# A change to a kernel

A Trainium2 kernel in raw Bass. Each change is traced through the code before it is run; then its result is given, and at the end why.

## The inputs

The reference program's inputs, by name, type and shape:

~~~text
x: float32 [2048, 256]
adj: float32 [2048, 2048]
L0_gnn_wq0: float32 [256, 256]
L0_gnn_bq0: float32 [256]
L0_gnn_wk0: float32 [256, 256]
L0_gnn_bk0: float32 [256]
L0_gnn_wv0: float32 [256, 256]
L0_gnn_bv0: float32 [256]
L0_gnn_wres: float32 [256, 256]
L0_gnn_bres: float32 [256]
L0_gnn_wq1: float32 [256, 256]
L0_gnn_bq1: float32 [256]
L0_gnn_wk1: float32 [256, 256]
L0_gnn_bk1: float32 [256]
L0_gnn_wv1: float32 [256, 256]
L0_gnn_bv1: float32 [256]
~~~

## The kernel

This version passes the check below. Lines that stand in the diff are not repeated here, as marked.

~~~python
from contextlib import ExitStack
import concourse.bass as bass
from concourse import mybir
from concourse.alu_op_type import AluOpType as ALU
F32 = mybir.dt.float32
F32R = mybir.dt.float32r
ACT = mybir.ActivationFunctionType
AX = mybir.AxisListType
P = 128
N = 2048
D = 256
CC = D // P
TILES = N // P
PAIRS = TILES // 2
PAIR = 2 * P
BANK = 512
ROUNDS = N // BANK
BLOCKS = BANK // P
LAYERS = 2
# ... lines 20 to 27 stand in the diff
            return ctx.enter_context(nc.sbuf_tensor(name, shape, dt))
        def sem(name):
            return ctx.enter_context(nc.semaphore(name))
        x_t = sb("x_t", [P, CC, N])
        q_all = sb("q_all", [P, CC, N])
        k_hl = sb("k_hl", [P, 2, CC, N], F32R)
        v_hl = sb("v_hl", [P, 2, TILES * D], F32R)
# ... lines 35 to 42 stand in the diff
        y = sb("y", [P, 2, D])
        y_norm = sb("y_norm", [P, 2, D])
        b_col = sb("b_col", [P, LAYERS, 2, CC])
        bq_scaled = sb("bq_scaled", [P, LAYERS, CC])
        b_row = sb("b_row", [P, 3, D])
        chunk_max = sb("chunk_max", [P, 2, ROUNDS])
        neg_max = sb("neg_max", [P, 2])
        row_sum = sb("row_sum", [P, 2])
        inv_sum = sb("inv_sum", [P, 2])
        stats = sb("stats", [P, 2, 6])
        mean_var = sb("mean_var", [P, 2, 2])
        var_eps = sb("var_eps", [P, 2])
# ... lines 55 to 68 stand in the diff
        bq_done = sem("bq_done")
        x_loaded = [sem(f"x_loaded{i}") for i in range(2)]
        x_hi_done, x_lo_done = sem("x_hi_done"), sem("x_lo_done")
        q_made, k_made, v_made, r_made = (sem(f"{n}_made") for n in "qkvr")
        q_kept, k_hi_kept = sem("q_kept"), sem("k_hi_kept")
        k_lo_kept, v_summed, r_kept = sem("k_lo_kept"), sem("v_summed"), sem("r_kept")
        v_hi_kept, v_lo_kept = sem("v_hi_kept"), sem("v_lo_kept")
        q_hi_ready, q_lo_ready = sem("q_hi_ready"), sem("q_lo_ready")
        scored = sem("scored")
        chunk_maxed, maxed = sem("chunk_maxed"), sem("maxed")
        exped = sem("exped")
        inverted = sem("inverted")
        adj_loaded = [sem(f"adj_loaded{i}") for i in range(2)]
        combined = sem("combined")
        turned = sem("turned")
        mix_hi, mix_lo = sem("mix_hi"), sem("mix_lo")
        mixed = sem("mixed")
        y_ready = sem("y_ready")
        x1_kept = sem("x1_kept")
        x1_turned = sem("x1_turned")
        x1T_kept = sem("x1T_kept")
        row_loaded = [sem(f"row_loaded{i}") for i in range(2)]
        x_added = sem("x_added")
        stats_made, moments_made = sem("stats_made"), sem("moments_made")
        eps_added, std_made = sem("eps_added"), sem("std_made")
        consts_made = sem("consts_made")
# ... lines 95 to 157 stand in the diff
            def norm_step(t, par):
                pool.wait_ge(y_ready, t + (TILES + 1))
                if isinstance(t, int):
                    pool.wait_ge(row_loaded[par], DMA * (t // 2 + 1))
                else:
                    pool.wait_ge(row_loaded[par], (t + (2 - par)) * (DMA // 2))
                pool.tensor_tensor(y[:, par], y[:, par], x_row[:, par], ALU.add).then_inc(x_added, 1)
                pool.wait_ge(moments_made, t + 1)
                pool.tensor_tensor(var_eps[:, par:par + 1], mean_var[:, par, 1:2], eps[:], ALU.add)\
                    .then_inc(eps_added, 1)
# ... lines 168 to 178 stand in the diff
                    norm_step(i * 2 + par, par)
        @block.scalar
        def _(act):
            act.dma_start(b_col[:], cols).then_inc(b_loaded, DMA)
# ... lines 183 to 233 stand in the diff
                    act.wait_ge(scored, (n - 1) * ROUNDS)
                nc.scalar.activation(q_hl[:, par, 0], q_all[:, :, bass.ds(t * P, P)], ACT.Copy)\
                    .then_inc(q_hi_ready, 1)
            def mix_hi_round(layer, t, par, j):
                n = t + layer * TILES
                act.wait_ge(turned, n * ROUNDS + (j + 1))
                if not isinstance(t, int) or n >= 2:
                    if j == 0:
                        act.wait_ge(mixed, n - 1)
# ... lines 243 to 248 stand in the diff
                    if not isinstance(t, int) or t - 3 >= 2:
                        act.wait_ge(x_added, t - 4)
                    act.dma_start(x_row[:, 1 - par], x[bass.ds((t - 3) * P, P), :])\
# ... lines 252 to 266 stand in the diff
                    mix_hi_round(layer, t - 1, 1 - par, 1)
                if layer == 0 and on["third"]:
                    act.wait_ge(x1_turned, t - 2)
                    nc.scalar.activation(x_t[:, :, bass.ds((t - 3) * P, P)],
                                         x1T_ps.rearrange("p (c a) -> p c a", c=CC), ACT.Copy)\
                        .then_inc(x1T_kept, 1)
# ... lines 273 to 299 stand in the diff
            for par in range(2):
# ... lines 301 to 355 stand in the diff
                nc.vector.tensor_tensor(q_hl[:, par, 1], q_all[:, :, bass.ds(t * P, P)],
                                        q_hl[:, par, 0].bitcast(F32), ALU.subtract).then_inc(q_lo_ready, 1)
            def max_chunk(n, par, j):
                dve.wait_ge(scored, n * ROUNDS + (j + 1))
                nc.vector.reduce_max(chunk_max[:, par, j:j + 1], scores_ps[:, j, :], AX.X)\
                    .then_inc(chunk_maxed, 1)
            def invert(n, par):
                dve.wait_ge(exped, n + 1)
                nc.vector.reciprocal(inv_sum[:, par:par + 1], row_sum[:, par:par + 1]).then_inc(inverted, 1)
            def combine(n, par, j):
                if j == 0:
                    dve.wait_ge(inverted, n + 1)
                    if isinstance(n, int):
                        dve.wait_ge(adj_loaded[par], DMA * (n // 2 + 1))
# ... lines 370 to 377 stand in the diff
                                        turned_ps[:, j % 2, :].rearrange("p (k a) -> p k a", a=P),
                                        mixT[:, par, 0, BLOCKS * j:BLOCKS * (j + 1), :].bitcast(F32),
                                        ALU.subtract).then_inc(mix_lo, 1)
            def add_residual(layer, t, par):
                n = t + layer * TILES
                dve.wait_ge(mixed, n + 1)
                if layer == 0 and (not isinstance(t, int) or t >= 2):
                    dve.wait_ge(x1_kept, t - 1)
                    dve.wait_ge(x1_turned, t - 1)
                if layer == 1 and (not isinstance(t, int) or t >= 2):
                    dve.wait_ge(normed, t - 1)
                nc.vector.scalar_tensor_tensor(y[:, par], mixed_ps, 0.0, x1[:, bass.ds(t * D, D)],
                                               ALU.max, ALU.add).then_inc(y_ready, 1)
            def statistics(t, par):
                dve.wait_ge(x_added, t + 1)
                nc.vector.bn_stats(stats[:, par], y[:, par]).then_inc(stats_made, 1)
            def moments(t, par):
                nc.vector.bn_aggr(mean_var[:, par], stats[:, par]).then_inc(moments_made, 1)
            def normalize(t, par):
                dve.wait_ge(std_made, t + 1)
                if isinstance(t, int):
                    if t >= 2:
                        dve.wait_ge(stored[par], DMA * (t // 2))
                else:
                    dve.wait_ge(stored[par], (t - par) * (DMA // 2))
                nc.vector.tensor_scalar(y_norm[:, par], y[:, par], mean_var[:, par, 0:1],
                                        inv_std[:, par:par + 1], ALU.subtract, ALU.mult).then_inc(normed, 1)
            def step(layer, t, par, on):
                n = t + layer * TILES
                for j in range(ROUNDS):
                    if on["previous"] and j < 2:
                        combine(n - 1, 1 - par, 2 + j)
                    if on["third"] and j == 2:
                        add_residual(layer, t - 3, 1 - par)
                    if on["tile"]:
                        max_chunk(n, par, j)
                if on["tile"]:
# ... lines 415 to 420 stand in the diff
                    statistics(t - 3, 1 - par)
                    dve.wait_ge(stats_made, t - 2)
                if on["previous"]:
# ... lines 424 to 429 stand in the diff
                if on["previous"]:
                    mix_lo_round(n - 1, 1 - par, 2)
                if on["tile"]:
# ... lines 433 to 497 stand in the diff
                    for i, (a, b) in enumerate(PARTS):
                        for cc in range(CC):
                            ins = nc.tensor.matmul(scores_ps[:, j, :], q_hl[:, par, a, cc, :],
                                                   k_hl[:, b, cc, j * BANK:(j + 1) * BANK],
                                                   start=(i == 0 and cc == 0), stop=(i == 2 and cc == CC - 1))
# ... lines 503 to 517 stand in the diff
                    for i, (a, b) in enumerate(PARTS):
                        ins = nc.tensor.matmul(mixed_ps, mixT[:, par, a, bt, :],
                                               v_hl[:, b, bt * D:(bt + 1) * D],
                                               start=(bt == 0 and i == 0), stop=(bt == TILES - 1 and i == 2))
                if j == ROUNDS - 1:
                    ins.then_inc(mixed, 1)
            def turn_x1(t, par):
                pe.wait_ge(y_ready, t + 1)
                if not isinstance(t, int) or t >= 1:
                    pe.wait_ge(x1T_kept, t)
                for cc in range(CC):
                    ins = nc.tensor.transpose(x1T_ps[:, cc * P:(cc + 1) * P],
                                              y[:, par, cc * P:(cc + 1) * P], ident[:])
                ins.then_inc(x1_turned, 1)
            def step(layer, t, par, on):
# ... lines 533 to 538 stand in the diff
                    if on["previous"]:
# ... lines 540 to 559 stand in the diff
    import concourse.bacc as bacc
    from concourse.bass_utils import run_bass_kernel_spmd
    nc = bacc.Bacc("TRN2", target_bir_lowering=False, num_devices=1)
    arrays = {}
    def dram(name, a):
        a = np.ascontiguousarray(a)
        arrays[name] = a
        return nc.dram_tensor(name, a.shape, mybir.dt.from_np(a.dtype), kind="ExternalInput").ap()
    w = {k[len("L0_gnn_"):]: np.asarray(v) for k, v in inputs.items() if k.startswith("L0_gnn_")}
    x = np.asarray(inputs["x"])
    x_ap = dram("x_rows", x)
# ... lines 571 to 577 stand in the diff
    ident = dram("identity", np.eye(P, dtype=np.float32))
    out = nc.dram_tensor("out", (N, D), F32, kind="ExternalOutput").ap()
    two_layer_attention(nc, x_ap, xT_ap, adj_ap, weights, cols, rows, ident, out)
    return run_bass_kernel_spmd(nc, [arrays], core_ids=[0]).results[0]["out"]
~~~

## The check

Each version is built for the chip and then run in the instruction-level simulator with its race detector on. The run must end, and the outputs must be finite and agree with the reference within bounds. A version can fail by a data race, a semaphore race, a deadlock, NaN or inf, wrong values, a read of memory that it has not written, or a refusal by the build. The simulator fills memory that was never written with NaN and refuses most reads of bytes that still belong to an earlier tile. The race detector takes semaphore waits and drains, with what follows from them, as order. Queue order serves between TensorE's matmuls and transposes, except in the row-tile case below; on another engine it does not order a compute instruction's write after an earlier compute instruction's read, whatever the distance. It also counts as data races, when nothing orders them, two engines on one PSUM bank and 32-partition quadrant, reads included; two matmuls from different row tiles of one tiling mode into one bank and quadrant; and two Pool instructions in which different Q7 cores both read or both write the same 16 partitions, the cores being counted from each operand's start partition. A wait on an engine's compute instruction covers its earlier compute instructions. Most reads of SBUF or PSUM bytes last written under another tensor's name are refused, padding included.

## Change 1, to the kernel above

~~~diff
--- before.py
+++ after.py
@@ -20,8 +20,10 @@
 DMA = 16
 EPS = 1e-5
 Q_SCALE = D ** -0.5
+NEXT_WEIGHTS = {3: 0, 4: 1, 5: 2}
+NEXT_EARLY = {TILES: (0, 1), TILES + 1: (2,), TILES + 2: (3, 4, 5, 6, 7)}
 PARTS = ((0, 0), (1, 0), (0, 1))
-WQ, WK, WV, WRES = range(4)
+WK, WQ, WV, WRES = range(4)
 def two_layer_attention(nc, x, xT, adj, weights, cols, rows, ident_in, out):
     with ExitStack() as ctx:
         def sb(name, shape, dt=F32):
@@ -35,8 +37,9 @@
         x1 = sb("x1", [P, TILES * D])
         w_hl = sb("w_hl", [P, 2, 4, CC, D], F32R)
         mixT = sb("mixT", [P, 2, 2, TILES, P], F32R)
-        probs = sb("probs", [P, 2, N])
-        adj_sb = sb("adj_sb", [P, 2, N])
+        x_hl = sb("x_hl", [P, 2, 2, CC, PAIR], F32R)
+        probs = sb("probs", [P, N])
+        mix = sb("mix", [P, 2, N])
         ident = sb("ident", [P, P])
         q_hl = sb("q_hl", [P, 2, 2, CC, P], F32R)
         x_row = sb("x_row", [P, 2, D])
@@ -55,14 +58,18 @@
         inv_std = sb("inv_std", [P, 2])
         minus_half = sb("minus_half", [P, 1])
         eps = sb("eps", [P, 1])
-        x_hl = mixT[:, :, :, 0:2 * CC, :].rearrange("p s h (c t) a -> p s h c (t a)", c=CC)
-        v_sum = probs[:, 0, 0:2 * PAIR * 2].rearrange("p (s n) -> p s n", s=2)
-        w_raw = probs[:, 1, :].rearrange("p (w c n) -> p w c n", w=4, c=CC)
+        v_sum = [y, y_norm]
+        w_raw = [[mix[:, 1, w * CC * D:(w + 1) * CC * D].rearrange("p (c n) -> p c n", c=CC) for w in range(4)],
+                 [x_row[:], y_norm[:], x_row[:]]]
         psum = ctx.enter_context(nc.psum_tensor("psum", [P, 8, BANK], F32))
         scores_ps = psum[:, 0:ROUNDS, :]
         turned_ps = psum[:, ROUNDS:ROUNDS + 2, :]
         mixed_ps = psum[:, 6, 0:D]
         x1T_ps = psum[:, 7, 0:D]
+        def early_ps(which, par):
+            return psum[:, 2 * par + which, :]
+        def late_ps(which, par):
+            return psum[:, 4 + 2 * par + which, :]
         w_loaded = [sem(f"w_loaded{i}") for i in range(4)]
         b_loaded = sem("b_loaded")
         w_hi_done, w_lo_done = sem("w_hi_done"), sem("w_lo_done")
@@ -95,63 +102,67 @@
         normed = sem("normed")
         stored = [sem(f"stored{i}") for i in range(2)]
         block = ctx.enter_context(nc.Block())
-        def over_pairs(eng, body):
-            with eng.Fori(0, PAIRS // 2) as i:
+        def on(t):
+            return {"tile": t < TILES, "previous": 1 <= t <= TILES,
+                    "second": 2 <= t <= TILES + 1, "third": 3 <= t <= TILES + 2,
+                    "next": 1 <= t < TILES - 1}
+        def over_steps(eng, step):
+            for t in range(6):
+                step(t, t % 2, on(t))
+            with eng.Fori(3, TILES // 2 - 1) as i:
                 for par in range(2):
-                    body(i * 2 + par, par)
-        def over_steps(eng, step):
-            def on(t):
-                return {"tile": t < TILES, "previous": 1 <= t <= TILES,
-                        "second": 2 <= t <= TILES + 1, "third": 3 <= t <= TILES + 2,
-                        "next": t + 1 < TILES}
-            for t in range(4):
-                step(t, t % 2, on(t))
-            with eng.Fori(2, TILES // 2 - 1) as i:
-                for par in range(2):
-                    step(i * 2 + par, par, on(4))
+                    step(i * 2 + par, par, on(6))
             for t in range(TILES - 2, TILES + 3):
                 step(t, t % 2, on(t))
         @block.sync
         def _(sp):
-            for w in range(4):
-                sp.dma_start(w_raw[:, w], weights[0][w].rearrange("(c p) n -> p c n", p=P))\
+            xT_v = xT.rearrange("(c p) n -> p c n", p=P)
+            def load_weight(layer, w):
+                sp.dma_start(w_raw[layer][w], weights[layer][w].rearrange("(c p) n -> p c n", p=P))\
                     .then_inc(w_loaded[w], DMA)
-                if w == 0:
-                    sp.dma_start(x_t[:, :, 0:PAIR], xT.rearrange("(c p) n -> p c n", p=P)[:, :, 0:PAIR])\
-                        .then_inc(x_loaded[0], DMA)
-            xT_v = xT.rearrange("(c p) n -> p c n", p=P)
+            def load_adj(layer, t):
+                if layer or t:
+                    sp.wait_ge(turned, (layer * TILES + t - 1) * ROUNDS) if layer else sp.wait_ge(w_lo_done, 4)
+                sp.dma_start(mix[:, t], adj[t * P:(t + 1) * P, :]).then_inc(adj_loaded[t], DMA)
+            load_weight(0, WK)
+            sp.dma_start(x_t[:, :, 0:PAIR], xT_v[:, :, 0:PAIR]).then_inc(x_loaded[0], DMA)
+            load_weight(0, WQ)
             sp.dma_start(x_t[:, :, PAIR:2 * PAIR], xT_v[:, :, PAIR:2 * PAIR]).then_inc(x_loaded[1], DMA)
+            load_weight(0, WV)
+            load_weight(0, WRES)
             with sp.Fori(1, PAIRS // 2) as i:
                 for par in range(2):
                     cols_ = bass.ds((i * 2 + par) * PAIR, PAIR)
                     sp.wait_ge(x_loaded[par], i * DMA)
                     sp.dma_start(x_t[:, :, cols_], xT_v[:, :, cols_]).then_inc(x_loaded[par], DMA)
             for layer in range(LAYERS):
-                for t in range(2):
-                    if layer:
-                        sp.wait_ge(combined, ROUNDS * (TILES + t - 1))
-                    sp.dma_start(adj_sb[:, t], adj[t * P:(t + 1) * P, :]).then_inc(adj_loaded[t], DMA)
                 if layer == 0:
-                    sp.wait_ge(w_lo_done, 4)
-                    for w in range(3):
-                        sp.dma_start(w_raw[:, w], weights[1][w].rearrange("(c p) n -> p c n", p=P))\
-                            .then_inc(w_loaded[w], DMA)
+                    load_weight(1, WK)
+                load_adj(layer, 0)
+                load_adj(layer, 1)
+                if layer == 0:
+                    sp.wait_ge(v_lo_kept, PAIRS)
+                    load_weight(1, WQ)
+                    sp.wait_ge(w_lo_done, 5)
+                    load_weight(1, WV)
                 with sp.Fori(1, TILES // 2) as i:
                     for par in range(2):
                         t = i * 2 + par
-                        sp.wait_ge(combined, (t + (layer * TILES - 1)) * ROUNDS)
-                        sp.dma_start(adj_sb[:, par], adj[bass.ds(t * P, P), :])\
+                        sp.wait_ge(turned, (t + (layer * TILES - 1)) * ROUNDS)
+                        sp.dma_start(mix[:, par], adj[bass.ds(t * P, P), :])\
                             .then_inc(adj_loaded[par], DMA)
         @block.gpsimd
         def _(pool):
             pool.memset(minus_half[:], -0.5).then_inc(consts_made, 1)
             pool.memset(eps[:], EPS).then_inc(consts_made, 1)
-            def keep_v_lo(layer, p, par):
-                m = p + layer * PAIRS
-                pool.wait_ge(v_hi_kept, m + 1)
-                at = bass.ds(p * (2 * D), 2 * D)
-                pool.tensor_tensor(v_hl[:, 1, at], v_sum[:, par], v_hl[:, 0, at].bitcast(F32),
-                                   ALU.subtract).then_inc(v_lo_kept, 1)
+            def keep_v_lo(layer):
+                with pool.Fori(0, PAIRS // 2) as i:
+                    for par in range(2):
+                        p = i * 2 + par
+                        pool.wait_ge(v_hi_kept, p + (layer * PAIRS + 1))
+                        at = bass.ds(p * (2 * D), 2 * D)
+                        pool.tensor_tensor(v_hl[:, 1, at], v_sum[par].rearrange("p h c -> p (h c)"),
+                                           v_hl[:, 0, at].bitcast(F32), ALU.subtract).then_inc(v_lo_kept, 1)
             def keep_x1(t, par):
                 pool.wait_ge(y_ready, t + 1)
                 pool.tensor_copy(x1[:, bass.ds(t * D, D)], y[:, par]).then_inc(x1_kept, 1)
@@ -168,11 +179,11 @@
                 pool.wait_ge(eps_added, t + 1)
                 pool.tensor_tensor(inv_std[:, par:par + 1], var_eps[:, par:par + 1], minus_half[:],
                                    ALU.pow).then_inc(std_made, 1)
-            over_pairs(pool, lambda p, par: keep_v_lo(0, p, par))
+            keep_v_lo(0)
             with pool.Fori(0, TILES // 2) as i:
                 for par in range(2):
                     keep_x1(i * 2 + par, par)
-            over_pairs(pool, lambda p, par: keep_v_lo(1, p, par))
+            keep_v_lo(1)
             pool.wait_ge(consts_made, 2)
             with pool.Fori(0, TILES // 2) as i:
                 for par in range(2):
@@ -183,51 +194,40 @@
             act.dma_start(ident[:], ident_in).then_inc(b_loaded, DMA)
             for i, b in enumerate(rows):
                 act.dma_start(b_row[:, i], b.partition_broadcast(P)).then_inc(b_loaded, DMA)
-            def split_weights(layer, count):
-                for w in range(count):
-                    act.wait_ge(w_loaded[w], DMA * (layer + 1))
-                    nc.scalar.activation(w_hl[:, 0, w], w_raw[:, w], ACT.Copy).then_inc(w_hi_done, 1)
-            def split_x(layer, p, par):
-                m = p + layer * PAIRS
+            def split_weight(layer, w):
+                act.wait_ge(w_loaded[w], DMA * (layer + 1))
+                nc.scalar.activation(w_hl[:, 0, w], w_raw[layer][w], ACT.Copy).then_inc(w_hi_done, 1)
+            def split_x(layer, p, late):
+                if p >= 2:
+                    act.wait_ge(v_made if late else q_made, layer * PAIRS + p - 1)
+                elif late:
+                    act.wait_ge(q_made, layer * PAIRS + PAIRS - 1 + p)
+                elif layer:
+                    act.wait_ge(v_made, layer * PAIRS)
                 if layer == 0:
-                    act.wait_ge(x_loaded[par], (p + (2 - par)) * (DMA // 2))
+                    act.wait_ge(x_loaded[p % 2], (p // 2 + 1) * DMA)
                 else:
-                    act.wait_ge(x1T_kept, p * 2 + 2)
-                if not isinstance(p, int) or m >= 2:
-                    act.wait_ge(k_made, m - 1)
-                    act.wait_ge(q_made, m - 1)
-                    act.wait_ge(v_made, m - 1)
-                    if layer == 0:
-                        act.wait_ge(r_made, m - 1)
-                nc.scalar.activation(x_hl[:, par, 0], x_t[:, :, bass.ds(p * PAIR, PAIR)], ACT.Copy)\
+                    act.wait_ge(x1T_kept, 2 * p + 2)
+                nc.scalar.activation(x_hl[:, p % 2, 0], x_t[:, :, p * PAIR:(p + 1) * PAIR], ACT.Copy)\
                     .then_inc(x_hi_done, 1)
-            def keep_projections(layer, p, par):
-                m = p + layer * PAIRS
-                at = bass.ds(p * PAIR, PAIR)
-                bank = 4 * par
+            def keep_early(layer, p):
+                m = layer * PAIRS + p
+                at = slice(p * PAIR, (p + 1) * PAIR)
                 act.wait_ge(k_made, m + 1)
                 for cc in range(CC):
-                    ins = nc.scalar.activation(k_hl[:, 0, cc, at], psum[:, bank + WK, cc * PAIR:(cc + 1) * PAIR],
+                    ins = nc.scalar.activation(k_hl[:, 0, cc, at], early_ps(WK, p % 2)[:, cc * PAIR:(cc + 1) * PAIR],
                                                ACT.Identity, bias=b_col[:, layer, 1, cc:cc + 1])
                 ins.then_inc(k_hi_kept, 1)
                 act.wait_ge(q_made, m + 1)
                 for cc in range(CC):
-                    ins = nc.scalar.activation(q_all[:, cc, at], psum[:, bank + WQ, cc * PAIR:(cc + 1) * PAIR],
+                    ins = nc.scalar.activation(q_all[:, cc, at], early_ps(WQ, p % 2)[:, cc * PAIR:(cc + 1) * PAIR],
                                                ACT.Identity, bias=bq_scaled[:, layer, cc:cc + 1], scale=Q_SCALE)
                 ins.then_inc(q_kept, 1)
-                act.wait_ge(v_summed, m + 1)
-                nc.scalar.activation(v_hl[:, 0, bass.ds(p * (2 * D), 2 * D)], v_sum[:, par], ACT.Copy)\
+            def keep_late(layer, p):
+                act.wait_ge(v_summed, layer * PAIRS + p + 1)
+                nc.scalar.activation(v_hl[:, 0, p * 2 * D:(p + 1) * 2 * D],
+                                     v_sum[p % 2].rearrange("p h c -> p (h c)"), ACT.Copy)\
                     .then_inc(v_hi_kept, 1)
-            def projections(layer):
-                split_x(layer, 0, 0)
-                split_x(layer, 1, 1)
-                keep_projections(layer, 0, 0)
-                with act.Fori(1, PAIRS // 2) as i:
-                    split_x(layer, i * 2, 0)
-                    keep_projections(layer, i * 2 - 1, 1)
-                    split_x(layer, i * 2 + 1, 1)
-                    keep_projections(layer, i * 2, 0)
-                keep_projections(layer, PAIRS - 1, 1)
             def split_q(layer, t, par):
                 n = t + layer * TILES
                 if not isinstance(t, int) or n >= 2:
@@ -243,6 +243,11 @@
                 nc.scalar.activation(mixT[:, par, 0, BLOCKS * j:BLOCKS * (j + 1), :],
                                      turned_ps[:, j % 2, :].rearrange("p (k a) -> p k a", a=P),
                                      ACT.Copy).then_inc(mix_hi, 1)
+            def late_half(layer, half):
+                for p in range(half * PAIRS // 2, (half + 1) * PAIRS // 2):
+                    keep_late(layer, p)
+                    if p + 2 < PAIRS:
+                        split_x(layer, p + 2, True)
             def step(layer, t, par, on):
                 n = t + layer * TILES
                 if layer == 1 and on["third"]:
@@ -252,15 +257,20 @@
                         .then_inc(row_loaded[1 - par], DMA)
                 if layer == 1 and (not isinstance(t, int) or t >= 4):
                     store(t - 4, par)
-                if on["previous"]:
+                first = isinstance(t, int) and t < 2
+                if on["previous"] and not first:
                     mix_hi_round(layer, t - 1, 1 - par, 0)
                 if on["tile"]:
                     act.wait_ge(maxed, n + 1)
-                    if not isinstance(t, int) or n >= 2:
-                        act.wait_ge(turned, (n - 1) * ROUNDS)
-                    nc.scalar.activation(probs[:, par], scores_ps.rearrange("p j n -> p (j n)"), ACT.Exp,
+                    if not isinstance(t, int) or n >= 1:
+                        act.wait_ge(combined, n * ROUNDS)
+                    nc.scalar.activation(probs[:], scores_ps.rearrange("p j n -> p (j n)"), ACT.Exp,
                                          bias=neg_max[:, par:par + 1], scale=1.0,
                                          accum_out=row_sum[:, par:par + 1]).then_inc(exped, 1)
+                if first:
+                    late_half(layer, t)
+                    if on["previous"]:
+                        mix_hi_round(layer, t - 1, 1 - par, 0)
                 if on["next"]:
                     split_q(layer, t + 1, 1 - par)
                 if on["previous"]:
@@ -273,27 +283,35 @@
                 if on["previous"]:
                     mix_hi_round(layer, t - 1, 1 - par, 2)
                     mix_hi_round(layer, t - 1, 1 - par, 3)
+                if layer == 0 and isinstance(t, int) and t in NEXT_WEIGHTS:
+                    split_weight(1, NEXT_WEIGHTS[t])
+                if layer == 0 and isinstance(t, int) and t in NEXT_EARLY:
+                    early(1, NEXT_EARLY[t])
             def store(t, par):
                 act.wait_ge(normed, t + 1)
                 act.dma_start(out[bass.ds(t * P, P), :], y_norm[:, par]).then_inc(stored[par], DMA)
-            act.wait_ge(b_loaded, 5 * DMA)
-            split_weights(0, 4)
-            act.wait_ge(bq_done, 1)
+            def early(layer, pairs):
+                for p in pairs:
+                    if p == 0:
+                        split_x(layer, 0, False)
+                        if layer == 0:
+                            split_weight(0, WQ)
+                        split_x(layer, 1, False)
+                        if layer == 0:
+                            split_weight(0, WV)
+                            split_weight(0, WRES)
+                            act.wait_ge(b_loaded, 5 * DMA)
+                            act.wait_ge(bq_done, 1)
+                    keep_early(layer, p)
+                    if p + 2 < PAIRS:
+                        split_x(layer, p + 2, False)
+            split_weight(0, WK)
+            early(0, range(PAIRS))
             for layer in range(LAYERS):
-                if layer == 0:
-                    pass
-                else:
-                    act.wait_ge(mixed, TILES)
-                    act.wait_ge(q_lo_ready, TILES)
-                projections(layer)
-                act.wait_ge(v_lo_kept, PAIRS * (layer + 1))
-                act.wait_ge(x_lo_done, PAIRS * (layer + 1))
-                act.wait_ge(v_made, PAIRS * (layer + 1))
-                act.wait_ge(r_made, PAIRS)
-                split_q(layer, 0, 0)
-                if layer == 0:
-                    split_weights(1, 3)
-                    act.wait_ge(w_lo_done, 7)
+                for t in range(2):
+                    split_q(layer, t, t)
+                for p in range(2):
+                    split_x(layer, p, True)
                 over_steps(act, lambda t, par, on, layer=layer: step(layer, t, par, on))
             for t in range(TILES - 1, TILES):
                 store(t, t % 2)
@@ -301,55 +319,60 @@
                 act.wait_ge(stored[par], DMA * (TILES // 2))
         @block.vector
         def _(dve):
-            dve.wait_ge(b_loaded, 5 * DMA)
-            nc.vector.tensor_scalar(bq_scaled[:], b_col[:, :, 0, :], Q_SCALE, None, ALU.mult)\
-                .then_inc(bq_done, 1)
-            def split_weights(layer, count):
-                for w in range(count):
-                    dve.wait_ge(w_hi_done, 4 * layer + w + 1)
-                    nc.vector.tensor_tensor(w_hl[:, 1, w], w_raw[:, w], w_hl[:, 0, w].bitcast(F32),
-                                            ALU.subtract).then_inc(w_lo_done, 1)
-            def split_x(layer, p, par):
-                m = p + layer * PAIRS
+            def split_weight(layer, w):
+                dve.wait_ge(w_hi_done, 4 * layer + w + 1)
+                nc.vector.tensor_tensor(w_hl[:, 1, w], w_raw[layer][w], w_hl[:, 0, w].bitcast(F32),
+                                        ALU.subtract).then_inc(w_lo_done, 1)
+            def split_x(layer, p, late):
+                m = (2 * layer + late) * PAIRS + p
                 dve.wait_ge(x_hi_done, m + 1)
-                nc.vector.tensor_tensor(x_hl[:, par, 1], x_t[:, :, bass.ds(p * PAIR, PAIR)],
-                                        x_hl[:, par, 0].bitcast(F32), ALU.subtract).then_inc(x_lo_done, 1)
-            def keep_projections(layer, p, par):
-                m = p + layer * PAIRS
-                at = bass.ds(p * PAIR, PAIR)
-                bank = 4 * par
-                dve.wait_ge(k_hi_kept, m + 1)
+                nc.vector.tensor_tensor(x_hl[:, p % 2, 1], x_t[:, :, p * PAIR:(p + 1) * PAIR],
+                                        x_hl[:, p % 2, 0].bitcast(F32), ALU.subtract).then_inc(x_lo_done, 1)
+            def keep_early(layer, p):
+                at = slice(p * PAIR, (p + 1) * PAIR)
+                dve.wait_ge(k_hi_kept, layer * PAIRS + p + 1)
                 for cc in range(CC):
                     ins = nc.vector.scalar_tensor_tensor(
-                        k_hl[:, 1, cc, at], psum[:, bank + WK, cc * PAIR:(cc + 1) * PAIR],
+                        k_hl[:, 1, cc, at], early_ps(WK, p % 2)[:, cc * PAIR:(cc + 1) * PAIR],
                         b_col[:, layer, 1, cc:cc + 1], k_hl[:, 0, cc, at].bitcast(F32),
                         ALU.add, ALU.subtract)
                 ins.then_inc(k_lo_kept, 1)
+            def keep_late(layer, p):
+                m = layer * PAIRS + p
                 dve.wait_ge(v_made, m + 1)
-                if not isinstance(p, int) or m >= 2:
+                if m >= 2:
                     dve.wait_ge(v_lo_kept, m - 1)
                 for h in range(2):
-                    ins = nc.vector.tensor_tensor(v_sum[:, par, h * D:(h + 1) * D],
-                                                  psum[:, bank + WV, h * D:(h + 1) * D],
+                    ins = nc.vector.tensor_tensor(v_sum[p % 2][:, h], late_ps(1, p % 2)[:, h * D:(h + 1) * D],
                                                   b_row[:, 2 * layer], ALU.add)
                 ins.then_inc(v_summed, 1)
                 if layer == 0:
-                    dve.wait_ge(r_made, m + 1)
                     for h in range(2):
-                        ins = nc.vector.tensor_tensor(x1[:, bass.ds(p * (2 * D) + h * D, D)],
-                                                      psum[:, bank + WRES, h * D:(h + 1) * D],
+                        ins = nc.vector.tensor_tensor(x1[:, (2 * p + h) * D:(2 * p + h + 1) * D],
+                                                      late_ps(0, p % 2)[:, h * D:(h + 1) * D],
                                                       b_row[:, 1], ALU.add)
                     ins.then_inc(r_kept, 1)
-            def projections(layer):
-                split_x(layer, 0, 0)
-                split_x(layer, 1, 1)
-                keep_projections(layer, 0, 0)
-                with dve.Fori(1, PAIRS // 2) as i:
-                    split_x(layer, i * 2, 0)
-                    keep_projections(layer, i * 2 - 1, 1)
-                    split_x(layer, i * 2 + 1, 1)
-                    keep_projections(layer, i * 2, 0)
-                keep_projections(layer, PAIRS - 1, 1)
+            def early(layer, pairs):
+                for p in pairs:
+                    if p == 0:
+                        split_x(layer, 0, False)
+                        if layer == 0:
+                            split_weight(0, WQ)
+                        split_x(layer, 1, False)
+                        if layer == 0:
+                            split_weight(0, WV)
+                            split_weight(0, WRES)
+                            dve.wait_ge(b_loaded, 5 * DMA)
+                            nc.vector.tensor_scalar(bq_scaled[:], b_col[:, :, 0, :], Q_SCALE, None, ALU.mult)\
+                                .then_inc(bq_done, 1)
+                    keep_early(layer, p)
+                    if p + 2 < PAIRS:
+                        split_x(layer, p + 2, False)
+            def late_half(layer, half):
+                for p in range(half * PAIRS // 2, (half + 1) * PAIRS // 2):
+                    keep_late(layer, p)
+                    if p + 2 < PAIRS:
+                        split_x(layer, p + 2, True)
             def split_q(layer, t, par):
                 n = t + layer * TILES
                 dve.wait_ge(q_hi_ready, n + 1)
@@ -370,8 +393,8 @@
                     else:
                         dve.wait_ge(adj_loaded[par], (n + (2 - par)) * (DMA // 2))
                 at = slice(j * BANK, (j + 1) * BANK)
-                nc.vector.scalar_tensor_tensor(probs[:, par, at], probs[:, par, at], inv_sum[:, par:par + 1],
-                                               adj_sb[:, par, at], ALU.mult, ALU.add).then_inc(combined, 1)
+                nc.vector.scalar_tensor_tensor(mix[:, par, at], probs[:, at], inv_sum[:, par:par + 1],
+                                               mix[:, par, at], ALU.mult, ALU.add).then_inc(combined, 1)
             def mix_lo_round(n, par, j):
                 dve.wait_ge(mix_hi, n * ROUNDS + (j + 1))
                 nc.vector.tensor_tensor(mixT[:, par, 1, BLOCKS * j:BLOCKS * (j + 1), :],
@@ -415,6 +438,8 @@
                     dve.wait_ge(chunk_maxed, (n + 1) * ROUNDS)
                     nc.vector.tensor_reduce(neg_max[:, par:par + 1], chunk_max[:, par], AX.X, ALU.max,
                                             negate=True).then_inc(maxed, 1)
+                if isinstance(t, int) and t < 2:
+                    late_half(layer, t)
                 if on["previous"]:
                     mix_lo_round(n - 1, 1 - par, 0)
                 if layer == 1 and on["third"]:
@@ -424,6 +449,8 @@
                     mix_lo_round(n - 1, 1 - par, 1)
                 if layer == 1 and on["third"]:
                     moments(t - 3, 1 - par)
+                if on["next"]:
+                    split_q(layer, t + 1, 1 - par)
                 if on["tile"]:
                     invert(n, par)
                     combine(n, par, 0)
@@ -433,65 +460,71 @@
                     combine(n, par, 1)
                 if on["previous"]:
                     mix_lo_round(n - 1, 1 - par, 3)
-                if on["next"]:
-                    split_q(layer, t + 1, 1 - par)
                 if layer == 1 and on["third"]:
                     normalize(t - 3, 1 - par)
-            split_weights(0, 4)
+                if layer == 0 and isinstance(t, int) and t in NEXT_WEIGHTS:
+                    split_weight(1, NEXT_WEIGHTS[t])
+                if layer == 0 and isinstance(t, int) and t in NEXT_EARLY:
+                    early(1, NEXT_EARLY[t])
+            split_weight(0, WK)
+            early(0, range(PAIRS))
             for layer in range(LAYERS):
-                if layer == 1:
-                    dve.wait_ge(turned, ROUNDS * TILES)
-                projections(layer)
-                split_q(layer, 0, 0)
-                if layer == 0:
-                    split_weights(1, 3)
+                for t in range(2):
+                    split_q(layer, t, t)
+                for p in range(2):
+                    split_x(layer, p, True)
                 over_steps(dve, lambda t, par, on, layer=layer: step(layer, t, par, on))
         @block.tensor
         def _(pe):
-            def projections(layer, p, par):
+            def feature_major(bank, w, par):
+                for cc in range(CC):
+                    for i, (a, b) in enumerate(PARTS):
+                        for dc in range(CC):
+                            ins = nc.tensor.matmul(bank[:, cc * PAIR:(cc + 1) * PAIR],
+                                                   w_hl[:, a, w, dc, cc * P:(cc + 1) * P],
+                                                   x_hl[:, par, b, dc, :],
+                                                   start=(i == 0 and dc == 0), stop=(i == 2 and dc == CC - 1))
+                return ins
+            def row_major(bank, w, par):
+                for h in range(2):
+                    for i, (a, b) in enumerate(PARTS):
+                        for dc in range(CC):
+                            ins = nc.tensor.matmul(bank[:, h * D:(h + 1) * D],
+                                                   x_hl[:, par, a, dc, h * P:(h + 1) * P],
+                                                   w_hl[:, b, w, dc, :],
+                                                   start=(i == 0 and dc == 0), stop=(i == 2 and dc == CC - 1))
+                return ins
+            def make_early(layer, p, par):
                 m = p + layer * PAIRS
-                bank = 4 * par
-                pe.wait_ge(x_lo_done, m + 1)
-                def feature_major(w, made):
-                    for cc in range(CC):
-                        for i, (a, b) in enumerate((a, b) for a, b in PARTS):
-                            for dc in range(CC):
-                                ins = nc.tensor.matmul(psum[:, bank + w, cc * PAIR:(cc + 1) * PAIR],
-                                                       w_hl[:, a, w, dc, cc * P:(cc + 1) * P],
-                                                       x_hl[:, par, b, dc, :],
-                                                       start=(i == 0 and dc == 0), stop=(i == 2 and dc == CC - 1))
-                    ins.then_inc(made, 1)
-                def row_major(w, made):
-                    for h in range(2):
-                        for i, (a, b) in enumerate(PARTS):
-                            for dc in range(CC):
-                                ins = nc.tensor.matmul(psum[:, bank + w, h * D:(h + 1) * D],
-                                                       x_hl[:, par, a, dc, h * P:(h + 1) * P],
-                                                       w_hl[:, b, w, dc, :],
-                                                       start=(i == 0 and dc == 0), stop=(i == 2 and dc == CC - 1))
-                    ins.then_inc(made, 1)
                 looped = not isinstance(p, int)
-                if looped:
+                pe.wait_ge(x_lo_done, p + (2 * layer * PAIRS + 1))
+                if looped or p >= 2:
                     pe.wait_ge(k_lo_kept, m - 1)
-                feature_major(WK, k_made)
-                if looped:
+                feature_major(early_ps(WK, par), WK, par).then_inc(k_made, 1)
+                if looped or p >= 2:
                     pe.wait_ge(q_kept, m - 1)
-                feature_major(WQ, q_made)
-                if looped:
+                if layer == 0 and not looped and p == 0:
+                    pe.wait_ge(w_lo_done, 2)
+                feature_major(early_ps(WQ, par), WQ, par).then_inc(q_made, 1)
+            def make_late(layer, p, par):
+                m = p + layer * PAIRS
+                pe.wait_ge(x_lo_done, p + ((2 * layer + 1) * PAIRS + 1))
+                if p >= 2:
                     pe.wait_ge(v_summed, m - 1)
-                row_major(WV, v_made)
+                    if layer == 0:
+                        pe.wait_ge(r_kept, m - 1)
                 if layer == 0:
-                    if looped:
-                        pe.wait_ge(r_kept, m - 1)
-                    row_major(WRES, r_made)
+                    row_major(late_ps(0, par), WRES, par)
+                row_major(late_ps(1, par), WV, par).then_inc(v_made, 1)
+            def late_half(layer, half):
+                for p in range(half * PAIRS // 2, (half + 1) * PAIRS // 2):
+                    make_late(layer, p, p % 2)
             def scores(layer, t, par):
                 n = t + layer * TILES
                 pe.wait_ge(q_lo_ready, n + 1)
                 if isinstance(t, int) and t == 0:
                     pe.wait_ge(q_kept, PAIRS * (layer + 1))
                     pe.wait_ge(k_lo_kept, PAIRS * (layer + 1))
-                    pe.wait_ge(v_summed, PAIRS * (layer + 1))
-                    pe.wait_ge(r_kept, PAIRS)
                 else:
                     pe.wait_ge(exped, n)
                 for j in range(ROUNDS):
@@ -503,15 +536,20 @@
                     ins.then_inc(scored, 1)
             def turn_round(n, par, j):
                 pe.wait_ge(combined, n * ROUNDS + (j + 1))
+                if isinstance(n, int) and n % TILES == 0 and j < 2:
+                    pe.wait_ge(v_summed, (n // TILES + 1) * PAIRS)
+                    pe.wait_ge(r_kept, PAIRS)
                 if not isinstance(n, int) or n * ROUNDS + j >= 2:
                     pe.wait_ge(mix_lo, n * ROUNDS + (j - 1))
                 for k in range(BLOCKS):
                     at = (BLOCKS * j + k) * P
                     ins = nc.tensor.transpose(turned_ps[:, j % 2, k * P:(k + 1) * P],
-                                              probs[:, par, at:at + P], ident[:])
+                                              mix[:, par, at:at + P], ident[:])
                 ins.then_inc(turned, 1)
             def mix_round(n, par, j):
                 pe.wait_ge(mix_lo, n * ROUNDS + (j + 1))
+                if j == 0 and isinstance(n, int) and n % TILES == 0:
+                    pe.wait_ge(v_lo_kept, (n // TILES + 1) * PAIRS)
                 if j == 0 and (not isinstance(n, int) or n >= 1):
                     pe.wait_ge(y_ready, n)
                 for bt in range(BLOCKS * j, BLOCKS * (j + 1)):
@@ -533,6 +571,11 @@
                 n = t + layer * TILES
                 if on["tile"]:
                     scores(layer, t, par)
+                if isinstance(t, int) and t < 2:
+                    if layer == 1 and t == 0:
+                        pe.wait_ge(w_lo_done, 7)
+                        pe.wait_ge(x1T_kept, TILES)
+                    late_half(layer, t)
                 if layer == 0 and on["third"]:
                     turn_x1(t - 3, 1 - par)
                 for j in range(ROUNDS):
@@ -540,20 +583,21 @@
                         turn_round(n - 1, 1 - par, j)
                     if on["second"]:
                         mix_round(n - 2, par, j)
+                if layer == 0 and isinstance(t, int) and t in NEXT_EARLY:
+                    if t == TILES:
+                        pe.wait_ge(exped, TILES)
+                        pe.wait_ge(w_lo_done, 6)
+                    for p in NEXT_EARLY[t]:
+                        make_early(1, p, p % 2)
+            pe.wait_ge(w_lo_done, 1)
+            make_early(0, 0, 0)
+            make_early(0, 1, 1)
+            with pe.Fori(1, PAIRS // 2) as i:
+                for par in range(2):
+                    make_early(0, i * 2 + par, par)
+            pe.wait_ge(b_loaded, 5 * DMA)
             pe.wait_ge(w_lo_done, 4)
             for layer in range(LAYERS):
-                if layer == 1:
-                    pe.wait_ge(exped, TILES)
-                    pe.wait_ge(mix_lo, TILES * ROUNDS)
-                    pe.wait_ge(y_ready, TILES)
-                    pe.wait_ge(w_lo_done, 7)
-                projections(layer, 0, 0)
-                projections(layer, 1, 1)
-                with pe.Fori(1, PAIRS // 2) as i:
-                    for par in range(2):
-                        projections(layer, i * 2 + par, par)
-                if layer == 0:
-                    pe.wait_ge(b_loaded, 5 * DMA)
                 over_steps(pe, lambda t, par, on, layer=layer: step(layer, t, par, on))
 def kernel(**inputs):
     import numpy as np
@@ -571,7 +615,7 @@
     xT_ap = dram("x_columns", x.T)
     adj_ap = dram("adj", np.asarray(inputs["adj"]))
     weights = [[dram(f"{name}T", w[name].T) for name in names]
-               for names in (("wq0", "wk0", "wv0", "wres"), ("wq1", "wk1", "wv1"))]
+               for names in (("wk0", "wq0", "wv0", "wres"), ("wk1", "wq1", "wv1"))]
     cols = dram("bias_columns", np.stack([[w[f"b{n}{layer}"].reshape(D // P, P) for n in "qk"]
                                           for layer in range(LAYERS)]).transpose(3, 0, 1, 2))
     rows = [dram(name, w[name]) for name in ("bv0", "bres", "bv1")]
~~~

### Trace

1. Hunks in order.
 - Constants: `NEXT_WEIGHTS`, `NEXT_EARLY`; WK and WQ swap.
 - Buffers: `x_hl` becomes its own tensor, `probs` halves, `adj_sb` becomes `mix`. `v_sum` moves to `y`/`y_norm`; `w_raw` moves to `mix[:, 1]` for layer 0 and `x_row`/`y_norm` for layer 1.
 - PSUM: early banks 0-3, late banks 4-7.
 - `over_steps`: steps 0-5 peeled, loop 6-13, tail 14-18; "next" starts at 1.
 - Sync: new load order, waits on `turned`, `v_lo_kept`, `w_lo_done`.
 - Pool: `keep_v_lo` reads `y`/`y_norm`.
 - ACT, DVE, PE: projections split into early (K, Q) and late (V, residual). Late work runs in steps 0-1; layer 1's early work runs in steps 16-18; layer 1 weights are split at steps 3-5.
 - Host: weight order.

2. Space. `probs` goes from 16384 to 8192 bytes per partition and `x_hl` adds 2*2*2*256*4 = 8192. `mix` equals `adj_sb` at 16384. The total is unchanged, so it fits as before.

3. Early phase, layer 0. ACT splits WK, x pair 0, WQ, x pair 1, WV, WRES; DVE follows in the same order, reaching `w_lo_done` 4. PE waits for 1, then `x_lo_done` 1, then 2 before WQ. For pair 2, PE needs `k_lo_kept` 1 and `q_kept` 1, and ACT's `split_x(0, 2)` needs `q_made` 1. Pair 7 needs `q_made` 6 for its split. `b_loaded` comes from ACT's own DMAs and `bq_done` from DVE. Nothing circular appears here.

4. Are the late x splits safe on `x_hl`? Late pair 0 waits `q_made` 7 (pair 6, slot 0), late pair 1 waits 8 (pair 7, slot 1), and late p>=2 waits `v_made` p-1. Each names the last PE reader of the slot. `x_lo_done` runs 1-8 early and 9-16 late, matching `p + ((2 * layer + 1) * PAIRS + 1)`.

5. Step 0. PE scores tile 0 into banks 0-3 after `q_kept` 8 and `k_lo_kept` 8, then makes late pairs 0-3 in banks 4-7. DVE takes the maxima, runs `keep_late` 0-3, then `invert(0)` and `combine(0, 0, 0)`, which needs `adj_loaded[0]` >= 16. Sync's `load_adj(0, 0)` has no wait, so that value arrives.

6. Step 1. DVE finishes combines 2 and 3 of tile 0, and ACT's exp of tile 1 waits `combined` 4, so the single `probs` buffer is free. Late pairs 4-7 follow and Pool brings `v_lo_kept` to 8. `combine(1, 1, 0)` needs `adj_loaded[1]` >= 16; `load_adj(0, 1)` waits only `w_lo_done` 4. Both steps can proceed.

7. Step 2: who loads adjacency tile 2? `combine(2, 0, 0)` executes `dve.wait_ge(adj_loaded[par], DMA * (n // 2 + 1))`, which is 16 * 2 = 32. The first 16 came from `load_adj(0, 0)`. The next increment on `adj_loaded[0]` is in sync's loop `sp.Fori(1, TILES // 2)` at i=1, par=0. Ahead of that loop sync executes, in order:
 - `sp.wait_ge(v_lo_kept, PAIRS)`: 8, met after step 1.
 - `load_weight(1, WQ)`.
 - `sp.wait_ge(w_lo_done, 5)`.
 - `load_weight(1, WV)`.

8. Who raises `w_lo_done` to 5? Only DVE's `split_weight` increments it. Layer 0 calls it for WK, WQ, WV and WRES, giving exactly 4. The fifth call is `split_weight(1, NEXT_WEIGHTS[t])`, and the smallest key of `NEXT_WEIGHTS` is 3, so it stands at the end of DVE's step 3. In `early(0, ...)` no layer 1 weight is split.

9. Could DVE reach the end of step 3 without passing step 2? Its stream is in order: step 2 contains `if on["tile"]: invert(n, par); combine(n, par, 0)`, and on(2)["tile"] is true. DVE therefore stops at `adj_loaded[0]` >= 32. Sync stops at `w_lo_done` >= 5 and cannot issue the DMA that would bring 32. ACT cannot help either: its `split_weight(1, 0)` raises only `w_hi_done`, and its step 3 lies behind `maxed` 4, which DVE must give. The cycle is DVE step 2 -> sync loop -> DVE step 3. No other queue increments `adj_loaded`, and no timing avoids it.

10. Remaining places: layer 1 weights. WK in `x_row` is loaded before any `x_row` use; WQ in `y_norm` waits `v_lo_kept` 8, covering both readers of the layer 0 sums; WV reuses `x_row` after DVE has read WK, which is what the wait for 5 protects. The protection is sound for the buffer, but its position holds up the adjacency loop.

11. `y` as the V sum in layer 1. DVE's `keep_late(1, 0)` writes both halves of `y` after `v_made` 9 and `v_lo_kept` 7. Pool's `keep_x1(14)` and `keep_x1(15)` read those halves. DVE's last wait on `x1_kept` is in `add_residual` at t=15, value 14, covering reads 0-13 only. PE's wait on `x1T_kept` 16 covers the transposes, not Pool's copies. `v_lo_kept` 7 is a layer 0 value. So those two reads are unordered with the write: a possible data race, but only in layer 1.

12. Layer 1 early work at step 16. PE waits `exped` 16 and `w_lo_done` 6 before writing banks 0-3; `x_lo_done` 17 matches 2*8+1. At step 18, ACT's last early split needs `x1T_kept` 16, given earlier in that same step. These counts agree.

13. Ranking. The race of step 11 lies beyond tile 15 of layer 0, while the wait cycle of steps 7-9 closes at tile 2 on every schedule. The forecast is a hang: DVE on `adj_loaded[0]` >= 32, sync on `w_lo_done` >= 5, and the other engines waiting behind DVE.

Verdict before the run: it deadlocks (chance of passing: 2 in 100).

### Result

The version deadlocked.

~~~text
DeadlockException: Deadlock detected!
simulate(): machine quiescent with 21 timeline(s) still parked — deadlock:
  core 0 I-1228: parked on SemWait { wait: SyncWait { sync_type: semaphore, id: 130, ant_name: Some("adj_loaded0"), wait_mode: sem_ge_imm, wait_value: Some(32), wait_reg: None }, receive_overhead_ns: 7 }
  core 0 I-2666: parked on SemWait { wait: SyncWait { sync_type: semaphore, id: 137, ant_name: Some("y_ready"), wait_mode: sem_ge_imm, wait_value: Some(1), wait_reg: None }, receive_overhead_ns: 29 }
[cut]
~~~

## Trying a fix

Steps 7 to 9 hold: I-1228, parked on `adj_loaded0` at 32, is DVE's `combine(2, 0, 0)`; the cut message leaves sync's `w_lo_done` 5 unseen. Tiles 2 and 3 must load before that wait. Step 11's race needs mending too.

~~~diff
--- before.py
+++ after.py
@@ -137,14 +137,17 @@
                     sp.dma_start(x_t[:, :, cols_], xT_v[:, :, cols_]).then_inc(x_loaded[par], DMA)
             for layer in range(LAYERS):
-                if layer == 0:
-                    load_weight(1, WK)
                 load_adj(layer, 0)
                 load_adj(layer, 1)
                 if layer == 0:
+                    load_weight(1, WK)
                     sp.wait_ge(v_lo_kept, PAIRS)
                     load_weight(1, WQ)
+                    for t in range(2, 4):
+                        sp.wait_ge(turned, (t - 1) * ROUNDS)
+                        sp.dma_start(mix[:, t % 2], adj[t * P:(t + 1) * P, :])\
+                            .then_inc(adj_loaded[t % 2], DMA)
                     sp.wait_ge(w_lo_done, 5)
                     load_weight(1, WV)
-                with sp.Fori(1, TILES // 2) as i:
+                with sp.Fori(2 if layer == 0 else 1, TILES // 2) as i:
                     for par in range(2):
                         t = i * 2 + par
@@ -341,4 +344,6 @@
                 m = layer * PAIRS + p
                 dve.wait_ge(v_made, m + 1)
+                if m == PAIRS:
+                    dve.wait_ge(x1_kept, TILES)
                 if m >= 2:
                     dve.wait_ge(v_lo_kept, m - 1)
~~~

Tiles 2 and 3 need only `turned` 4 and 8, so DVE reaches the end of step 3 and gives `w_lo_done` 5; tile 4 follows before step 4 needs it. Layer 0 still makes eight loads per slot. WK's second load now follows `w_lo_done` 4, and `x1_kept` 16 is given before layer 1's late sums. No space is added. The remaining risk is an unseen race in layer 1 or in a left-out line. Chance of passing: 84 in 100.

The patched version passed the check.

The run confirms that the cycle is gone; the patched version was not run on a chip. It cures the fault and keeps the change. It gives up the early issue of layer 1's WK load, which now follows `w_lo_done` 4, and tile 4's adjacency load still stands behind `w_lo_done` 5. No run tested the `x1_kept` wait or the WK move alone, so neither is proven necessary.

## Why change 1 failed

The deciding rule comes from the code: in-order queues whose waits each need the other's later increment never move. The passing kernel also loaded layer 1 weights before the loop, but into the slots of `probs` that layer 0's weights had used, one for each weight, after `w_lo_done` 4, which was reached before the steps. The Trainium skill's page on debugging hangs lists unsatisfiable semaphore waits as a cause, so a chip would hang too (not run).

The trace in hindsight. The forecast was right, by the real cause. Steps 7 to 9 decided it. The result confirms the parked wait for 32; sync's own wait is a reading of the code, and the passing run of the patched version agrees with it. Step 11's second fault was never reached by the failing run. Recounted, `add_residual` at t=15 waits for `x1_kept` 14, which leaves the copies of tiles 14 and 15 unordered with `keep_late(1, 0)`. The patched version adds `dve.wait_ge(x1_kept, TILES)`. That race is likely, not shown by a run. The trace did not look at the second use of `w_loaded[0]`.

To carry over. When a wait is put on a queue ahead of other work, find everything that must run before the awaited increment, on any engine, and check that none of it needs work that stands behind the wait on that queue.
